# Spacing out the first two tiles' embedding gathers on the GpSimd queue with timed fills of a scratch buffer

A Trainium2 kernel in raw Bass, reviewed for correctness before it was run.

## The reference

~~~python
import numpy as np
import jax
import jax.numpy as jnp
def _softmax(x, axis=-1):
    return jax.nn.softmax(x, axis=axis)
def _gelu(x):
    return jax.nn.gelu(x, approximate=True)
def _silu(x):
    return jax.nn.silu(x)
def _sigmoid(x):
    return jax.nn.sigmoid(x)
def _layernorm(x, axis=-1, eps=1e-05):
    m = jnp.mean(x, axis=axis, keepdims=True)
    v = jnp.var(x, axis=axis, keepdims=True)
    return (x - m) / jnp.sqrt(v + eps)
def _scatter_add(tgt, idx, src, axis=0):
    return tgt.at[idx].add(src)
def _segment_sum(src, seg, n):
    return jax.ops.segment_sum(src, seg, n)
kernel_name = 'mk_dlrm_tower_d1_rec_r8_7f3dee'
def setup_inputs(seed: int=0):
    np.random.seed(seed)
    _w = jnp.asarray
    def _rec_inputs():
        import jax
        import jax.numpy as jnp
        _tk = jax.random.key(seed)
        ids = jnp.stack([jax.random.randint(jax.random.fold_in(_tk, 200 + f), (2048,), 0, v, jnp.int32) for f, v in enumerate([125000, 1000, 12500, 1000, 1000, 1250, 12500, 1250, 12500, 1000, 12500, 1000, 1250, 1250, 12500, 1250, 1250, 1000, 1000, 1250, 1250, 12500, 12500, 1250, 1250, 12500])], axis=1)
        tbl_0 = 0.05 * jax.random.normal(jax.random.fold_in(_tk, 500 + 0), (125000, 128), jnp.float32)
        tbl_1 = 0.05 * jax.random.normal(jax.random.fold_in(_tk, 500 + 1), (1000, 128), jnp.float32)
        tbl_2 = 0.05 * jax.random.normal(jax.random.fold_in(_tk, 500 + 2), (12500, 128), jnp.float32)
        tbl_3 = 0.05 * jax.random.normal(jax.random.fold_in(_tk, 500 + 3), (1000, 128), jnp.float32)
        tbl_4 = 0.05 * jax.random.normal(jax.random.fold_in(_tk, 500 + 4), (1000, 128), jnp.float32)
        tbl_5 = 0.05 * jax.random.normal(jax.random.fold_in(_tk, 500 + 5), (1250, 128), jnp.float32)
        tbl_6 = 0.05 * jax.random.normal(jax.random.fold_in(_tk, 500 + 6), (12500, 128), jnp.float32)
        tbl_7 = 0.05 * jax.random.normal(jax.random.fold_in(_tk, 500 + 7), (1250, 128), jnp.float32)
        tbl_8 = 0.05 * jax.random.normal(jax.random.fold_in(_tk, 500 + 8), (12500, 128), jnp.float32)
        tbl_9 = 0.05 * jax.random.normal(jax.random.fold_in(_tk, 500 + 9), (1000, 128), jnp.float32)
        tbl_10 = 0.05 * jax.random.normal(jax.random.fold_in(_tk, 500 + 10), (12500, 128), jnp.float32)
        tbl_11 = 0.05 * jax.random.normal(jax.random.fold_in(_tk, 500 + 11), (1000, 128), jnp.float32)
        tbl_12 = 0.05 * jax.random.normal(jax.random.fold_in(_tk, 500 + 12), (1250, 128), jnp.float32)
        tbl_13 = 0.05 * jax.random.normal(jax.random.fold_in(_tk, 500 + 13), (1250, 128), jnp.float32)
        tbl_14 = 0.05 * jax.random.normal(jax.random.fold_in(_tk, 500 + 14), (12500, 128), jnp.float32)
        tbl_15 = 0.05 * jax.random.normal(jax.random.fold_in(_tk, 500 + 15), (1250, 128), jnp.float32)
        tbl_16 = 0.05 * jax.random.normal(jax.random.fold_in(_tk, 500 + 16), (1250, 128), jnp.float32)
        tbl_17 = 0.05 * jax.random.normal(jax.random.fold_in(_tk, 500 + 17), (1000, 128), jnp.float32)
        tbl_18 = 0.05 * jax.random.normal(jax.random.fold_in(_tk, 500 + 18), (1000, 128), jnp.float32)
        tbl_19 = 0.05 * jax.random.normal(jax.random.fold_in(_tk, 500 + 19), (1250, 128), jnp.float32)
        tbl_20 = 0.05 * jax.random.normal(jax.random.fold_in(_tk, 500 + 20), (1250, 128), jnp.float32)
        tbl_21 = 0.05 * jax.random.normal(jax.random.fold_in(_tk, 500 + 21), (12500, 128), jnp.float32)
        tbl_22 = 0.05 * jax.random.normal(jax.random.fold_in(_tk, 500 + 22), (12500, 128), jnp.float32)
        tbl_23 = 0.05 * jax.random.normal(jax.random.fold_in(_tk, 500 + 23), (1250, 128), jnp.float32)
        tbl_24 = 0.05 * jax.random.normal(jax.random.fold_in(_tk, 500 + 24), (1250, 128), jnp.float32)
        tbl_25 = 0.05 * jax.random.normal(jax.random.fold_in(_tk, 500 + 25), (12500, 128), jnp.float32)
        _rk = jax.random.fold_in(_tk, 7)
        r_dense_features = -0.000292821 + 1.00034 * jax.random.normal(jax.random.fold_in(_rk, 101), (2048, 128), jnp.float32)
        W_top1 = 0.0405887 * jax.random.normal(jax.random.fold_in(_tk, 801), (607, 512), jnp.float32)
        W_top2 = 0.0441942 * jax.random.normal(jax.random.fold_in(_tk, 802), (512, 256), jnp.float32)
        W_top3 = 0.0625 * jax.random.normal(jax.random.fold_in(_tk, 803), (256, 1), jnp.float32)
        b_top1 = jnp.zeros((512,), jnp.float32)
        b_top2 = jnp.zeros((256,), jnp.float32)
        return (r_dense_features, ids, tbl_0, tbl_1, tbl_2, tbl_3, tbl_4, tbl_5, tbl_6, tbl_7, tbl_8, tbl_9, tbl_10, tbl_11, tbl_12, tbl_13, tbl_14, tbl_15, tbl_16, tbl_17, tbl_18, tbl_19, tbl_20, tbl_21, tbl_22, tbl_23, tbl_24, tbl_25, W_top1, b_top1, W_top2, b_top2, W_top3)
    r_dense_features, ids, tbl_0, tbl_1, tbl_2, tbl_3, tbl_4, tbl_5, tbl_6, tbl_7, tbl_8, tbl_9, tbl_10, tbl_11, tbl_12, tbl_13, tbl_14, tbl_15, tbl_16, tbl_17, tbl_18, tbl_19, tbl_20, tbl_21, tbl_22, tbl_23, tbl_24, tbl_25, W_top1, b_top1, W_top2, b_top2, W_top3 = _rec_inputs()
    def _L0_rec_setup():
        import jax, jax.numpy as jnp
        import numpy as np
        F = 26
        _TRIU_I, _TRIU_J = np.triu_indices(F + 1, k=1)
        key = jax.random.key(seed)
        k1, k2 = jax.random.split(key)
        B, D = (4096, 128)
        dense_features = jax.random.normal(k1, (B, D), dtype=jnp.float32)
        sparse_features = jax.random.normal(k2, (B, F, D), dtype=jnp.float32)
        return {'dense_features': dense_features, 'sparse_features': sparse_features}
    _L0_rec_all = _L0_rec_setup()
    _L0_rec_in = {k: v for k, v in _L0_rec_all.items() if k in ()}
    del _L0_rec_all
    return {'r_dense_features': r_dense_features, 'ids': ids, 'tbl_0': tbl_0, 'tbl_1': tbl_1, 'tbl_2': tbl_2, 'tbl_3': tbl_3, 'tbl_4': tbl_4, 'tbl_5': tbl_5, 'tbl_6': tbl_6, 'tbl_7': tbl_7, 'tbl_8': tbl_8, 'tbl_9': tbl_9, 'tbl_10': tbl_10, 'tbl_11': tbl_11, 'tbl_12': tbl_12, 'tbl_13': tbl_13, 'tbl_14': tbl_14, 'tbl_15': tbl_15, 'tbl_16': tbl_16, 'tbl_17': tbl_17, 'tbl_18': tbl_18, 'tbl_19': tbl_19, 'tbl_20': tbl_20, 'tbl_21': tbl_21, 'tbl_22': tbl_22, 'tbl_23': tbl_23, 'tbl_24': tbl_24, 'tbl_25': tbl_25, 'W_top1': W_top1, 'b_top1': b_top1, 'W_top2': W_top2, 'b_top2': b_top2, 'W_top3': W_top3}
def reference(r_dense_features, ids, tbl_0, tbl_1, tbl_2, tbl_3, tbl_4, tbl_5, tbl_6, tbl_7, tbl_8, tbl_9, tbl_10, tbl_11, tbl_12, tbl_13, tbl_14, tbl_15, tbl_16, tbl_17, tbl_18, tbl_19, tbl_20, tbl_21, tbl_22, tbl_23, tbl_24, tbl_25, W_top1, b_top1, W_top2, b_top2, W_top3):
    import jax
    import jax.numpy as jnp
    def _L0_rec_ref(dense_features, sparse_features):
        import jax, jax.numpy as jnp
        import numpy as np
        F = 26
        _TRIU_I, _TRIU_J = np.triu_indices(F + 1, k=1)
        combined = jnp.concatenate([dense_features[:, None, :], sparse_features], axis=1)
        interactions = jnp.einsum('bfd,bgd->bfg', combined, combined)
        interactions_flat = interactions[:, _TRIU_I, _TRIU_J]
        return jnp.concatenate([dense_features, interactions_flat], axis=1)
    e = jnp.stack([tbl_0[ids[:, 0]], tbl_1[ids[:, 1]], tbl_2[ids[:, 2]], tbl_3[ids[:, 3]], tbl_4[ids[:, 4]], tbl_5[ids[:, 5]], tbl_6[ids[:, 6]], tbl_7[ids[:, 7]], tbl_8[ids[:, 8]], tbl_9[ids[:, 9]], tbl_10[ids[:, 10]], tbl_11[ids[:, 11]], tbl_12[ids[:, 12]], tbl_13[ids[:, 13]], tbl_14[ids[:, 14]], tbl_15[ids[:, 15]], tbl_16[ids[:, 16]], tbl_17[ids[:, 17]], tbl_18[ids[:, 18]], tbl_19[ids[:, 19]], tbl_20[ids[:, 20]], tbl_21[ids[:, 21]], tbl_22[ids[:, 22]], tbl_23[ids[:, 23]], tbl_24[ids[:, 24]], tbl_25[ids[:, 25]]], axis=1)
    z = _L0_rec_ref(r_dense_features, e)
    z = z.reshape(z.shape[0], -1)
    h = jnp.concatenate([z, r_dense_features], axis=1)
    h = jnp.maximum(h @ W_top1 + b_top1, 0.0)
    h = jnp.maximum(h @ W_top2 + b_top2, 0.0)
    y = h @ W_top3
    return y
_drawn_inputs = setup_inputs
def setup_inputs(seed=0):
    import zlib
    import numpy as np
    out = dict(_drawn_inputs(seed))
    spreads = {'b_top1': (0.0, 0.1), 'b_top2': (0.0, 0.1)}
    factors = {}
    for name, (base, spread) in spreads.items():
        noise = np.random.default_rng([zlib.crc32(name.encode()), seed]).standard_normal(out[name].shape)
        drawn = base * np.exp(spread * noise) if base else spread * noise
        out[name] = jnp.asarray(drawn.astype(out[name].dtype))
    for name, factor in factors.items():
        out[name] = (out[name] * factor).astype(out[name].dtype)
    return out
~~~

## The kernel before

This version passed the check below.

~~~python
import concourse.bass as bass
from concourse import mybir
from contextlib import ExitStack
P = 128
TABLES = 26
F = TABLES + 1
HALF = F // 2
QUAD = 32
QUADS = P // QUAD
GROUP = 4
LOOKED_UP = 10
GATHERED = TABLES - LOOKED_UP
GROUPS = -(-GATHERED // GROUP)
LOOK_GROUPS = -(-LOOKED_UP // 2)
COLS = 4
DENSE_PAIRS = 4
COL_LOADS = -(-LOOKED_UP // COLS)
LOOK_FIRST = 3
SLOTS = 3
EARLY = 3
PACE_LEAD = 0.7
PIECES = 8
FLIP_BANKS = 3
MARK_CHUNKS = 28
FEAT_PITCH = 28
F_PER_CHUNK = 9
CHUNKS = F // F_PER_CHUNK
CHUNK = F_PER_CHUNK * HALF
G_EXT = F + HALF
BANK = 512
def pair_index(i, j):
    return i * F - i * (i + 1) // 2 + (j - i - 1)
def feature_order(table_rows):
    by_size = sorted(range(TABLES), key=lambda t: table_rows[t])
    small = by_size[:LOOKED_UP]
    return [t for t in range(TABLES) if t not in small] + small
def row_chunk(rows):
    return max(r for r in range(1, P + 1) if rows % r == 0)
def tower(nc, dense_columns, ids_by_sample, ids_in_pairs, row_numbers, tables, small_rows, eye, w1_pairs, w1, b1,
          w2, b2, w3, out):
    fp32, fp32r, i32 = mybir.dt.float32, mybir.dt.float32r, mybir.dt.int32
    ALU = mybir.AluOpType
    ACT = mybir.ActivationFunctionType
    batch, H1, H2 = dense_columns.shape[1], w1.shape[1], w2.shape[1]
    tiles = batch // P
    pairs = tiles // 2
    H1C, H2C = H1 // P, H2 // P
    PAIRS = F * (F - 1) // 2
    order = feature_order([t.shape[0] for t in tables])
    small = [tables[t] for t in order[GATHERED:]]
    R = [row_chunk(t.shape[0]) for t in small]
    N_CHUNKS = [t.shape[0] // r for t, r in zip(small, R)]
    MAX_CHUNKS = max(N_CHUNKS)
    FIRST_CHUNK = [sum(N_CHUNKS[:s]) for s in range(LOOKED_UP)]
    HALVES = 2 * LOOKED_UP
    SIZES = [n // 2 for n in N_CHUNKS for _ in range(2)]
    MARKS_AT = []
    for size in SIZES:
        at = MARKS_AT[-1] + SIZES[len(MARKS_AT) - 1] if MARKS_AT else 0
        MARKS_AT.append(at if at + size <= MARK_CHUNKS else 0)
    def marks_meet(g, h):
        a, b = MARKS_AT[g], MARKS_AT[h]
        return a < b + SIZES[h] and b < a + SIZES[g]
    MARKS_BACK = [min(back for back in range(1, HALVES + 1) if marks_meet((h - back) % HALVES, h))
                  for h in range(HALVES)]
    AHEAD = max(h for h in range(1, HALVES + 1) if sum(SIZES[:h]) <= MARK_CHUNKS)
    assert H1C == GROUPS == 4 and H2C == 2 and PIECES == 2 * GROUPS
    ctx = ExitStack()
    with ctx:
        def sb(name, shape, dt=fp32):
            return ctx.enter_context(nc.sbuf_tensor(name, shape, dt))
        def pb(name, shape):
            return ctx.enter_context(nc.psum_tensor(name, shape, fp32))
        def sem(name):
            return ctx.enter_context(nc.semaphore(name))
        idx = sb("idx", [P, tiles, TABLES], i32)
        dense_sb = sb("dense_sb", [P, DENSE_PAIRS, 2 * P])
        emb = sb("emb", [P, SLOTS, GATHERED * P])
        hi = [sb(f"hi_{s}", [P, N_CHUNKS[s], P], fp32r) for s in range(LOOKED_UP)]
        lo = [sb(f"lo_{s}", [P, N_CHUNKS[s], P], fp32r) for s in range(LOOKED_UP)]
        row_no = sb("row_no", [P, LOOKED_UP, MAX_CHUNKS])
        id_cols = sb("id_cols", [P, LOOKED_UP, 2 * P], mybir.dt.int16)
        marks = sb("marks", [P, MARK_CHUNKS, 2 * P], fp32r)
        ident = sb("ident", [P, P])
        feats = sb("feats", [P, 2, P, FEAT_PITCH])
        dots = sb("dots", [P, G_EXT * QUAD])
        pair_dots = sb("pair_dots", [P, F, HALF])
        xT = sb("xT", [P, CHUNKS, 2, P])
        w1p_sb = sb("w1p_sb", [P, CHUNKS, H1])
        w1d_sb = sb("w1d_sb", [P, H1])
        w2_sb = sb("w2_sb", [P, H1C, H2])
        w3_sb = sb("w3_sb", [P, H2C])
        b1_sb = sb("b1_sb", [P, H1C])
        b2_sb = sb("b2_sb", [P, H2C])
        hT = sb("hT", [P, H1C + H2C, 2 * P])
        y_sb = sb("y_sb", [1, 2 * P])
        h1T, h2T = hT[:, 0:H1C, :], hT[:, H1C:H1C + H2C, :]
        IN_FEATS = 5
        whole = feats[:, :, :, :].rearrange("d u p f -> d (u p f)")
        places = [whole[:, MAX_CHUNKS * P * s:MAX_CHUNKS * P * (s + 1)].rearrange("p (c d) -> p c d", d=P)
                  for s in range(IN_FEATS)]
        places += [dots[:, :].rearrange("p (c d) -> p c d", d=P),
                   w2_sb[:, :, :].rearrange("p c (u d) -> p (c u) d", d=P),
                   hT[:, :, :].rearrange("p c (u d) -> p (c u) d", d=P),
                   w1p_sb[:, :, :].rearrange("p c (u d) -> p (c u) d", d=P)]
        PLACES = len(places)
        w1b_sb = xT[:, :, :, :].rearrange("p c u s -> p (c u s)")[:, 0:H1]
        def place(s):
            return s if s < PLACES else (IN_FEATS, PLACES - 2, PLACES - 1)[s - PLACES]
        def waiting(s):
            return places[place(s)][:, 0:N_CHUNKS[s], :]
        flip_ps = pb("flip_ps", [P, FLIP_BANKS, GROUP, P])
        gram_ps = pb("gram_ps", [P, QUAD, QUAD])
        pairs_ps = pb("pairs_ps", [P, CHUNKS, P])
        mlp_ps = pb("mlp_ps", [P, 2, BANK])
        s_idx = [sem("first_idx_loaded"), sem("idx_loaded")]
        s_ident = sem("ident_loaded")
        s_weights = sem("weights_loaded")
        s_w1_parts = sem("w1_dense_parts_loaded")
        s_raw = [sem(f"raw_table_loaded_{v}") for v in range(PLACES)]
        s_rows = sem("row_numbers_loaded")
        s_cols = [sem(f"id_columns_loaded_{g}") for g in range(COL_LOADS)]
        s_emb = [[sem(f"gathered_{v}_{k}") for k in range(GROUPS)] for v in range(SLOTS)]
        s_dense = [sem(f"dense_loaded_{b}") for b in range(2)]
        s_dense_kept = sem("pairs_dense_kept")
        s_zeroed = sem("gram_psum_zeroed")
        s_hi = sem("tables_hi")
        s_lo = sem("tables_lo")
        s_marked = sem("half_tables_marked")
        s_looked = sem("half_tables_looked_up")
        s_flip = sem("groups_flipped")
        s_kept = [sem("even_tiles_groups_kept"), sem("odd_tiles_groups_kept")]
        s_found = sem("looked_up_groups_kept")
        s_gram = sem("gram_pieces")
        s_blocks = sem("dots_transposed")
        s_unroll = sem("tiles_unrolled")
        s_pairs = sem("tiles_paired")
        s_xT = sem("tiles_in_xT")
        s_w1d = sem("w1_dense_summed")
        s_mm = sem("mlp_products")
        s_act = sem("mlp_activations")
        s_out = sem("out_stored")
        block = ctx.enter_context(nc.Block())
        def features_in(k):
            return range(1 + GROUP * k, 1 + min(GROUP * (k + 1), GATHERED))
        def columns_in(g):
            return slice(COLS * g, min(COLS * (g + 1), LOOKED_UP))
        def looked_in(k):
            return range(2 * k, min(2 * k + 2, LOOKED_UP))
        turns = []
        for i in range(pairs):
            early = LOOK_FIRST
            turns += [("look", i, k) for k in range(early)]
            turns += [("flip", 2 * i, k) for k in range(GROUPS)] if i < EARLY else []
            turns += [("look", i, k) for k in range(early, LOOK_GROUPS)]
            turns += [("flip", 2 * i + 1, k) for k in range(GROUPS)]
            turns += [("flip", 2 * i + 2, k) for k in range(GROUPS)] if EARLY <= i + 1 < pairs else []
        turn_of = {what: m for m, what in enumerate(turns)}
        def turn_look(i, k):
            return turn_of["look", i, k]
        def turn_flip(t, k):
            return turn_of["flip", t, k]
        emptied_by = {turn_look(i, k): (s_found, LOOK_GROUPS * i + k + 1)
                      for i in range(pairs) for k in range(LOOK_GROUPS)}
        emptied_by |= {turn_flip(t, k): (s_kept[t % 2], GROUPS * (t // 2) + k + 1)
                       for t in range(tiles) for k in range(GROUPS)}
        STEPS = H1C + H2C + 1
        def places_of(i):
            def looks(h):
                return s_looked, HALVES * i + h + 1, 1.15
            def part_of_layers(q):
                return [(s_mm, STEPS * (i - 1) + q + 1, 1.9)] if i else []
            def piece(t, part):
                return s_gram, PIECES * t + part + 1, 0.4
            def flips(t, k):
                return [(s_flip, GROUPS * t + k + 1, 0.7)] if t % 2 or EARLY <= t // 2 < pairs else []
            even, odd, following = 2 * i, 2 * i + 1, 2 * i + 2
            places = [looks(h) for h in range(HALVES)] + part_of_layers(0)
            for k in range(GROUPS):
                places += [piece(even, 2 * k)] + flips(odd, k) + [piece(even, 2 * k + 1)] + part_of_layers(k + 1)
            places += [piece(odd, 0)] + flips(following, 0) + [piece(odd, 1)] + flips(following, 1)
            places += [piece(odd, 2), piece(odd, 3)] + part_of_layers(H1C + 1) + [piece(odd, 4)]
            places += flips(following, 2) + [piece(odd, 5)] + flips(following, 3) + [piece(odd, 6)]
            return places + part_of_layers(H1C + H2C) + [piece(odd, 7)]
        reached = []
        for i in range(pairs):
            spent, whole_pair = 0, sum(place[2] for place in places_of(i))
            for signal, value, length in places_of(i):
                spent += length
                reached.append((i + spent / whole_pair, signal, value))
        def pace(t, n):
            due = (GATHERED * t + n) / (2 * GATHERED) - PACE_LEAD
            behind = [place[1:] for place in reached if place[0] <= due]
            return behind[-1] if behind else None
        @block.sync
        def _(sp):
            def load_columns(i, of, g=0):
                sp.dma_start(id_cols[:, of, :], ids_in_pairs[i:i + 1, of, :].broadcast_to(
                    [P, of.stop - of.start, 2 * P])).then_inc(s_cols[g], 16)
            def load_table(s):
                sp.dma_start(waiting(s), small_rows[:, FIRST_CHUNK[s]:FIRST_CHUNK[s] + N_CHUNKS[s], :]
                             ).then_inc(s_raw[place(s)], 16)
            def load_dense(i, n):
                sp.dma_start(dense_sb[:, i % DENSE_PAIRS:i % DENSE_PAIRS + n, :],
                             dense_columns[:, 2 * P * i:2 * P * (i + n)].rearrange("d (i n) -> d i n", i=n)
                             ).then_inc(s_dense[i // 2 % 2], 16)
            def store(i):
                sp.wait_ge(s_act, STEPS * (i + 1))
                sp.dma_start(out[2 * P * i:2 * P * (i + 1), :].rearrange("p o -> o p"),
                             y_sb[:, :]).then_inc(s_out, 16)
            sp.dma_start(idx[:, 0, :], ids_by_sample[:, 0, :]).then_inc(s_idx[0], 16)
            load_columns(0, columns_in(0))
            load_table(0)
            sp.dma_start(row_no[:, :, :], row_numbers).then_inc(s_rows, 16)
            load_table(1)
            sp.dma_start(idx[:, 1:tiles, :], ids_by_sample[:, 1:tiles, :]).then_inc(s_idx[1], 16)
            sp.dma_start(ident[:, :], eye).then_inc(s_ident, 16)
            for s in range(2, LOOKED_UP):
                if s % COLS == 0:
                    load_columns(0, columns_in(s // COLS), s // COLS)
                if s == PLACES:
                    load_dense(0, 2)
                    load_dense(2, 2)
                    sp.dma_start(w1d_sb[:, :], w1[0:P, :]).then_inc(s_w1_parts, 16)
                    sp.dma_start(w1b_sb, w1[P + PAIRS:2 * P + PAIRS, :]).then_inc(s_w1_parts, 16)
                if s >= PLACES:
                    sp.wait_ge(s_lo, place(s) + 1)
                load_table(s)
            sp.dma_start(w3_sb[:, :], w3).then_inc(s_weights, 16)
            sp.dma_start(b1_sb[:, :], b1).then_inc(s_weights, 16)
            sp.dma_start(b2_sb[:, :], b2).then_inc(s_weights, 16)
            sp.wait_ge(s_lo, LOOKED_UP)
            sp.dma_start(w2_sb[:, :, :], w2.rearrange("(c p) n -> p c n", p=P)).then_inc(s_weights, 16)
            sp.dma_start(w1p_sb[0:CHUNK, :, :], w1_pairs).then_inc(s_weights, 16)
            for i in range(1, pairs):
                sp.wait_ge(s_marked, HALVES * i)
                load_columns(i, slice(0, LOOKED_UP))
                if i >= 2:
                    store(i - 2)
                if DENSE_PAIRS <= i + 1 < pairs and i % 2:
                    sp.wait_ge(s_mm, STEPS * (i + 2 - DENSE_PAIRS) + H1C)
                    load_dense(i + 1, 2)
            store(pairs - 2)
            store(pairs - 1)
            sp.wait_ge(s_out, 16 * pairs)
        @block.gpsimd
        def _(pool):
            for t in range(tiles):
                v = t % SLOTS
                if t < 2:
                    pool.wait_ge(s_idx[t], 16)
                for k in range(GROUPS):
                    if t >= SLOTS:
                        pool.wait_ge(s_flip, GROUPS * (t - SLOTS) + k + 1)
                    for f in features_in(k):
                        if pace(t, f - 1):
                            pool.wait_ge(*pace(t, f - 1))
                        nc.gpsimd.indirect_dma_start(
                            emb[:, v, (f - 1) * P:f * P], None, tables[order[f - 1]][:, :],
                            bass.IndirectOffsetOnAxis(ap=idx[:, t, order[f - 1]:order[f - 1] + 1], axis=0),
                        ).then_inc(s_emb[v][k], 16)
        @block.tensor
        def _(pe):
            def await_bank(m):
                if m >= FLIP_BANKS:
                    pe.wait_ge(*emptied_by[m - FLIP_BANKS])
            def flip(t, k):
                v, m = t % SLOTS, turn_flip(t, k)
                await_bank(m)
                pe.wait_ge(s_emb[v][k], 16 * len(features_in(k)) * (t // SLOTS + 1))
                for f in features_in(k):
                    last = nc.tensor.transpose(flip_ps[:, m % FLIP_BANKS, (f - 1) % GROUP, :], emb[:, v, (f - 1) * P:f * P],
                                               ident[:, :])
                last.then_inc(s_flip, 1)
            def look_up(i, k):
                m = turn_look(i, k)
                await_bank(m)
                for s in looked_in(k):
                    half = N_CHUNKS[s] // 2
                    if i == 0:
                        pe.wait_ge(s_lo, s + 1)
                    for x in range(2):
                        h = 2 * s + x
                        pe.wait_ge(s_marked, HALVES * i + h + 1)
                        for c in range(half):
                            for part in (hi, lo):
                                last = nc.tensor.matmul(
                                    flip_ps[:, m % FLIP_BANKS, 2 * (s % 2):2 * (s % 2) + 2, :],
                                    part[s][0:R[s], half * x + c, :],
                                    marks[0:R[s], MARKS_AT[h] + c, :],
                                    start=(x == 0 and c == 0 and part is hi),
                                    stop=(x == 1 and c == half - 1 and part is lo))
                        last.then_inc(s_looked, 1)
            def gram(t, part):
                u = t % 2
                if part == 0:
                    pe.wait_ge(s_kept[u], GROUPS * (t // 2 + 1))
                    pe.wait_ge(s_found, LOOK_GROUPS * (t // 2 + 1))
                    pe.wait_ge(s_dense_kept, t // 2 + 1)
                    if t:
                        pe.wait_ge(s_blocks, 2 * t)
                for n in range(QUAD // PIECES * part, QUAD // PIECES * (part + 1)):
                    for j in range(QUADS):
                        row = feats[:, u, QUAD * j + n, 0:F]
                        last = nc.tensor.matmul(gram_ps[QUAD * j:QUAD * j + F, n, 0:F], row, row,
                                                start=True, stop=True)
                last.then_inc(s_gram, 1)
            def pair_rows(t):
                pe.wait_ge(s_unroll, t + 1)
                if t:
                    pe.wait_ge(s_xT, t)
                rows = pair_dots[:, :, :].rearrange("p f k -> p (f k)")
                for c in range(CHUNKS):
                    last = nc.tensor.transpose(pairs_ps[0:CHUNK, c, :], rows[:, CHUNK * c:CHUNK * (c + 1)],
                                               ident[:, :])
                last.then_inc(s_pairs, 1)
            def layer(i, q):
                bank = mlp_ps[:, q % 2, 0:2 * P]
                if q == 0:
                    pe.wait_ge(s_xT, 2 * i + 2)
                if q != 1 and (i or q):
                    pe.wait_ge(s_act, STEPS * i + max(q - 1, 0))
                if q < H1C:
                    for c in range(CHUNKS):
                        nc.tensor.matmul(bank, w1p_sb[0:CHUNK, c, q * P:(q + 1) * P],
                                         xT[0:CHUNK, c, :, :], start=(c == 0), stop=False)
                    last = nc.tensor.matmul(bank, w1d_sb[:, q * P:(q + 1) * P],
                                            dense_sb[:, i % DENSE_PAIRS, :], start=False, stop=True)
                else:
                    for c in range(H1C):
                        if q == H1C:
                            pe.wait_ge(s_act, STEPS * i + c + 1)
                        last = nc.tensor.matmul(bank, w2_sb[:, c, (q - H1C) * P:(q - H1C + 1) * P],
                                                h1T[:, c, :], start=(c == 0), stop=(c == H1C - 1))
                last.then_inc(s_mm, 1)
            def third_layer(i):
                for c in range(H2C):
                    pe.wait_ge(s_act, STEPS * i + H1C + c + 1)
                    last = nc.tensor.matmul(mlp_ps[0:1, 0, 0:2 * P], w3_sb[:, c:c + 1], h2T[:, c, :],
                                            start=(c == 0), stop=(c == H2C - 1))
                last.then_inc(s_mm, 1)
            def looking_up(i, groups=range(LOOK_GROUPS)):
                for k in groups:
                    look_up(i, k)
                    if i and k == 1:
                        pair_rows(2 * i - 1)
            def grams(t, part):
                gram(t, part)
                flip(t + 1, part // 2)
                gram(t, part + 1)
            def even_gram(i):
                layer(i - 1, 0)
                for k in range(GROUPS):
                    gram(2 * i, 2 * k)
                    flip(2 * i + 1, k)
                    gram(2 * i, 2 * k + 1)
                    if k + 1 < H1C:
                        layer(i - 1, k + 1)
            def odd_gram(i):
                def next_flip(k):
                    if i + 1 >= EARLY:
                        flip(2 * i + 2, k)
                layer(i - 1, H1C)
                gram(2 * i + 1, 0)
                next_flip(0)
                gram(2 * i + 1, 1)
                next_flip(1)
                gram(2 * i + 1, 2)
                pair_rows(2 * i)
                gram(2 * i + 1, 3)
                layer(i - 1, H1C + 1)
                gram(2 * i + 1, 4)
                next_flip(2)
                gram(2 * i + 1, 5)
                next_flip(3)
                gram(2 * i + 1, 6)
                third_layer(i - 1)
                gram(2 * i + 1, 7)
            pe.wait_ge(s_zeroed, 1)
            last = pairs - 1
            for i in range(pairs):
                looking_up(i, range(LOOK_FIRST))
                if i == 0:
                    pe.wait_ge(s_ident, 16)
                if i < EARLY:
                    for k in range(GROUPS):
                        flip(2 * i, k)
                looking_up(i, range(LOOK_FIRST, LOOK_GROUPS))
                if i == 0:
                    for part in range(0, PIECES, 2):
                        grams(0, part)
                    for part in range(PIECES):
                        gram(1, part)
                    pair_rows(0)
                    continue
                if i == 1:
                    pe.wait_ge(s_weights, 16 * 5)
                    pe.wait_ge(s_w1d, 1)
                even_gram(i)
                if i < last:
                    odd_gram(i)
            layer(last - 1, H1C)
            for part in range(PIECES):
                gram(tiles - 1, part)
                if part == 3:
                    pair_rows(tiles - 2)
            layer(last - 1, H1C + 1)
            pair_rows(tiles - 1)
            third_layer(last - 1)
            for q in range(H1C + H2C):
                layer(last, q)
            third_layer(last)
        def keep_flipped(engine, copy, t, k):
            u, m, n = t % 2, turn_flip(t, k), len(features_in(k))
            engine.wait_ge(s_flip, GROUPS * t + k + 1)
            copy(feats[:, u, :, 1 + GROUP * k:1 + GROUP * k + n],
                 flip_ps[:, m % FLIP_BANKS, 0:n, :].rearrange("d f p -> d p f")).then_inc(s_kept[u], 1)
        @block.vector
        def _(dve):
            def lay_out(t):
                dve.wait_ge(s_gram, PIECES * (t + 1))
                if t:
                    dve.wait_ge(s_unroll, t)
                for g0, n in ((0, F), (F, HALF)):
                    nc.vector.transpose(
                        dots[:, g0 * QUAD:(g0 + n) * QUAD].rearrange("p (g f) -> p g f", f=QUAD),
                        gram_ps[:, :, 0:n].rearrange("p n g -> p g n")).then_inc(s_blocks, 1)
                dve.wait_ge(s_blocks, 2 * (t + 1))
                if t:
                    dve.wait_ge(s_pairs, t)
                src = bass.AP(tensor=dots, offset=QUAD, ap=[[G_EXT * QUAD, P], [QUAD + 1, F], [QUAD, HALF]])
                nc.vector.tensor_copy(pair_dots[:, :, :], src).then_inc(s_unroll, 1)
            def mark(i, h):
                s, x = h // 2, h % 2
                half = N_CHUNKS[s] // 2
                if h == 0 or i == 0 and h % (2 * COLS) == 0:
                    dve.wait_ge(s_cols[s // COLS], 16 * (i + 1))
                g = HALVES * i + h
                if g >= MARKS_BACK[h]:
                    dve.wait_ge(s_looked, g - MARKS_BACK[h] + 1)
                for c in range(half):
                    last = nc.vector.tensor_scalar(
                        marks[0:R[s], MARKS_AT[h] + c, :], id_cols[0:R[s], s, :],
                        row_no[0:R[s], s, half * x + c:half * x + c + 1], None, ALU.is_equal)
                last.then_inc(s_marked, 1)
            def split_lo(s):
                dve.wait_ge(s_hi, s + 1)
                nc.vector.tensor_tensor(lo[s][0:R[s], :, :], waiting(s)[0:R[s], :, :], hi[s][0:R[s], :, :].bitcast(fp32),
                                        ALU.subtract).then_inc(s_lo, 1)
            nc.vector.memset(gram_ps[:, :, :], 0.0).then_inc(s_zeroed, 1)
            for s in range(LOOKED_UP):
                split_lo(s)
                if s == 0:
                    dve.wait_ge(s_rows, 16)
                mark(0, 2 * s)
                mark(0, 2 * s + 1)
            dve.wait_ge(s_w1_parts, 16 * 2)
            nc.vector.tensor_tensor(w1d_sb[:, :], w1d_sb[:, :], w1b_sb, ALU.add).then_inc(s_w1d, 1)
            for h in range(4):
                mark(1, h)
            lay_out(0)
            for i in range(1, pairs):
                lay_out(2 * i - 1)
                for h in range(4 if i == 1 else AHEAD, HALVES):
                    mark(i, h)
                lay_out(2 * i)
                if i + 1 < pairs:
                    for h in range(AHEAD):
                        mark(i + 1, h)
            lay_out(tiles - 1)
        @block.scalar
        def _(act):
            def keep(t, k):
                keep_flipped(act, nc.scalar.copy, t, k)
            def keep_looked(i, k):
                m, f, n = turn_look(i, k), 1 + GATHERED + 2 * k, len(looked_in(k))
                act.wait_ge(s_looked, 2 * (LOOKED_UP * i + looked_in(k)[-1] + 1))
                nc.scalar.copy(feats[:, :, :, f:f + n].rearrange("d u p f -> d f u p"),
                               flip_ps[:, m % FLIP_BANKS, 0:2 * n, :].rearrange("d (f u) p -> d f u p", u=2)
                               ).then_inc(s_found, 1)
            def keep_dense(i):
                act.wait_ge(s_dense[i // 2 % 2], 16 * (i // DENSE_PAIRS + 1))
                if i:
                    act.wait_ge(s_gram, PIECES * 2 * i)
                nc.scalar.copy(feats[:, :, :, 0], dense_sb[:, i % DENSE_PAIRS, :].rearrange(
                    "d (u p) -> d u p", u=2)).then_inc(s_dense_kept, 1)
            def keep_pairs(t):
                if t >= 2:
                    act.wait_ge(s_mm, STEPS * (t // 2 - 1) + H1C)
                act.wait_ge(s_pairs, t + 1)
                nc.scalar.copy(xT[0:CHUNK, :, t % 2, :], pairs_ps[0:CHUNK, :, :]).then_inc(s_xT, 1)
            def activate(i, chunks):
                for q in chunks:
                    act.wait_ge(s_mm, STEPS * i + q + 1)
                    h, b, c = (h1T, b1_sb, q) if q < H1C else (h2T, b2_sb, q - H1C)
                    nc.scalar.activation(h[:, c, :], mlp_ps[:, q % 2, 0:2 * P], ACT.Relu,
                                         bias=b[:, c:c + 1]).then_inc(s_act, 1)
            def keep_y(i):
                act.wait_ge(s_mm, STEPS * (i + 1))
                if i:
                    act.wait_ge(s_out, 16 * i)
                nc.scalar.copy(y_sb[:, :], mlp_ps[0:1, 0, 0:2 * P]).then_inc(s_act, 1)
            def keep_lookups(i, groups):
                for k in groups:
                    keep_looked(i, k)
                    if i and k == 0:
                        keep_dense(i)
                    if i and k == 1:
                        keep_pairs(2 * i - 1)
            def keep_all(t, groups=range(GROUPS)):
                for k in groups:
                    keep(t, k)
            for s in range(LOOKED_UP):
                act.wait_ge(s_raw[place(s)], 16 * (1 if s < PLACES else 2))
                nc.scalar.copy(hi[s][0:R[s], :, :], waiting(s)[0:R[s], :, :]).then_inc(s_hi, 1)
                if s == IN_FEATS + 1:
                    act.wait_ge(s_lo, IN_FEATS)
                    keep_looked(0, 0)
                if s == IN_FEATS + 3:
                    keep_looked(0, 1)
            keep_looked(0, 2)
            keep_dense(0)
            for i in range(pairs):
                if i:
                    keep_lookups(i, range(LOOK_FIRST))
                if i < EARLY:
                    keep_all(2 * i)
                keep_lookups(i, range(LOOK_FIRST, LOOK_GROUPS))
                if i == 0:
                    keep_all(1)
                    keep_pairs(0)
                    continue
                if i == 1:
                    act.wait_ge(s_weights, 16 * 5)
                for k in range(GROUPS):
                    activate(i - 1, range(k, k + 1))
                    keep_all(2 * i + 1, range(k, k + 1))
                activate(i - 1, range(H1C, H1C + 1))
                if i + 1 < pairs:
                    if i + 1 >= EARLY:
                        keep_all(2 * i + 2, range(0, 2))
                    keep_pairs(2 * i)
                    activate(i - 1, range(H1C + 1, H1C + H2C))
                    if i + 1 >= EARLY:
                        keep_all(2 * i + 2, range(2, GROUPS))
                    keep_y(i - 1)
            keep_pairs(tiles - 2)
            activate(pairs - 2, range(H1C + 1, H1C + H2C))
            keep_pairs(tiles - 1)
            keep_y(pairs - 2)
            activate(pairs - 1, range(H1C + H2C))
            keep_y(pairs - 1)
def kernel(**inputs):
    import numpy as np
    import concourse.bacc as bacc
    from concourse.bass_utils import run_bass_kernel_spmd
    nc = bacc.Bacc("TRN2", target_bir_lowering=False, num_devices=1)
    arrays = {}
    def dram(name, a):
        a = np.ascontiguousarray(a)
        arrays[name] = a
        return nc.dram_tensor(name, a.shape, mybir.dt.from_np(a.dtype), kind="ExternalInput").ap()
    dense = np.asarray(inputs["r_dense_features"])
    ids_a = np.asarray(inputs["ids"])
    tables = [dram(f"tbl_{f}", inputs[f"tbl_{f}"]) for f in range(TABLES)]
    order = feature_order([t.shape[0] for t in tables])
    small = order[GATHERED:]
    tiles = dense.shape[0] // P
    ids_by_sample = dram("ids_by_sample", ids_a.reshape(tiles, P, TABLES).transpose(1, 0, 2))
    ids_in_pairs = np.ascontiguousarray(ids_a[:, small].reshape(tiles // 2, 2 * P, LOOKED_UP).transpose(0, 2, 1))
    ids_in_pairs = ids_in_pairs.view(np.int16)[:, :, ::2]
    n_chunks = np.array([tables[t].shape[0] // row_chunk(tables[t].shape[0]) for t in small])
    chunk = np.arange(n_chunks.max())
    row_numbers = (np.arange(P)[:, None, None] * n_chunks[:, None] + chunk).astype(np.float32)
    w1 = np.asarray(inputs["W_top1"])
    place = [0] + [t + 1 for t in order]
    rows = np.empty((F_PER_CHUNK, HALF, CHUNKS), np.int64)
    for f in range(F):
        for k in range(1, HALF + 1):
            i, j = sorted((place[f], place[(f + k) % F]))
            rows[f % F_PER_CHUNK, k - 1, f // F_PER_CHUNK] = P + pair_index(i, j)
    w1_pairs = w1[rows.reshape(CHUNK, CHUNKS)]
    small_rows = np.zeros((P, n_chunks.sum(), P), np.float32)
    for s, t in enumerate(small):
        rows_of = np.asarray(inputs[f"tbl_{t}"]).reshape(-1, n_chunks[s], P)
        small_rows[0:len(rows_of), n_chunks[:s].sum():n_chunks[:s + 1].sum(), :] = rows_of
    def columns(a):
        return np.asarray(a).reshape(-1, P).T
    out = nc.dram_tensor("out_y", (dense.shape[0], 1), mybir.dt.float32, kind="ExternalOutput").ap()
    tower(nc, dram("dense_columns", dense.T), ids_by_sample, dram("ids_in_pairs", ids_in_pairs), dram("row_numbers", row_numbers), tables,
          dram("small_rows", small_rows), dram("eye", np.eye(P, dtype=np.float32)), dram("w1_pairs", w1_pairs),
          dram("w1", w1), dram("b1", columns(inputs["b_top1"])), dram("w2", inputs["W_top2"]),
          dram("b2", columns(inputs["b_top2"])), dram("w3", columns(inputs["W_top3"])), out)
    r = run_bass_kernel_spmd(nc, [arrays], core_ids=[0])
    return r.results[0]["out_y"]
~~~

## The change

The 32 indirect gathers of tiles 0 and 1 are issued at the start, while the small tables, ids and row numbers are still loading. The change spreads them out so that the start-up loads are not crowded by a burst of gathers on the shared DMA engines. After each of these gathers GpSimd fills a 384-column scratch tile, `pause`, and the next gather waits until that fill has finished, counted on the new semaphore `s_paused`. From tile 2 on, the existing `pace` waits alone set the rhythm.

~~~diff
--- before.py
+++ after.py
@@ -18,8 +18,9 @@
 LOOK_FIRST = 3
 SLOTS = 3
 EARLY = 3
 PACE_LEAD = 0.7
+PAUSE_FIRST = 384
 PIECES = 8
 FLIP_BANKS = 3
 MARK_CHUNKS = 28
 FEAT_PITCH = 28
@@ -81,8 +82,9 @@
         row_no = sb("row_no", [P, LOOKED_UP, MAX_CHUNKS])
         id_cols = sb("id_cols", [P, LOOKED_UP, 2 * P], mybir.dt.int16)
         marks = sb("marks", [P, MARK_CHUNKS, 2 * P], fp32r)
         ident = sb("ident", [P, P])
+        pause = sb("pause", [P, PAUSE_FIRST])
         feats = sb("feats", [P, 2, P, FEAT_PITCH])
         dots = sb("dots", [P, G_EXT * QUAD])
         pair_dots = sb("pair_dots", [P, F, HALF])
         xT = sb("xT", [P, CHUNKS, 2, P])
@@ -113,8 +115,9 @@
         gram_ps = pb("gram_ps", [P, QUAD, QUAD])
         pairs_ps = pb("pairs_ps", [P, CHUNKS, P])
         mlp_ps = pb("mlp_ps", [P, 2, BANK])
         s_idx = [sem("first_idx_loaded"), sem("idx_loaded")]
+        s_paused = sem("pauses_over")
         s_ident = sem("ident_loaded")
         s_weights = sem("weights_loaded")
         s_w1_parts = sem("w1_dense_parts_loaded")
         s_raw = [sem(f"raw_table_loaded_{v}") for v in range(PLACES)]
@@ -254,12 +257,16 @@
                         pool.wait_ge(s_flip, GROUPS * (t - SLOTS) + k + 1)
                     for f in features_in(k):
                         if pace(t, f - 1):
                             pool.wait_ge(*pace(t, f - 1))
+                        if t < 2 and (t, f) != (0, 1):
+                            pool.wait_ge(s_paused, GATHERED * t + f - 1)
                         nc.gpsimd.indirect_dma_start(
                             emb[:, v, (f - 1) * P:f * P], None, tables[order[f - 1]][:, :],
                             bass.IndirectOffsetOnAxis(ap=idx[:, t, order[f - 1]:order[f - 1] + 1], axis=0),
                         ).then_inc(s_emb[v][k], 16)
+                        if t < 2:
+                            nc.gpsimd.memset(pause[:, :], 0.0).then_inc(s_paused, 1)
         @block.tensor
         def _(pe):
             def await_bank(m):
                 if m >= FLIP_BANKS:
~~~

## The check

The check is the build for the chip, then a run in the instruction-level simulator with its race detector on. The run must end, and the outputs must be finite and agree with the reference within bounds. The ways it can end:

A. it passes
B. a data race: two accesses to the same memory (SBUF, PSUM or DRAM) that nothing orders, a PSUM bank conflict among them
C. a semaphore race: a wait that different increments can meet, or an increment or clear that is not ordered with a wait and can change what the wait sees
D. deadlock or hang: instructions wait on each other for ever, whether the build finds the cycle, the simulator stops, or the run times out
E. NaN or inf turns up in an output or on the way
F. wrong values: finite, but they differ from the reference by more than the check allows
G. a read of memory that was never written or still holds another tile's data, or an access out of bounds
H. the build refuses the kernel: no space, an operand or instruction that the hardware rules do not allow, or a check of the builder such as low-precision accumulation
I. the chip stops the program with an error

## The review, before the run

The change adds one SBUF tensor, one semaphore, 32 GpSimd memsets and 31 waits. No operand of existing work changes, so the questions are counts, the order of accesses to `pause`, new wait cycles, and space.

**Counts on `s_paused`.** `GATHERED` is 26 - 10 = 16 and `GROUPS` is 4. `features_in(k)` gives 1-4, 5-8, 9-12 and 13-16, so f runs from 1 to 16 in order.
- Before gather (t, f), exactly 16t + (f - 1) memsets have been issued. The wait is `GATHERED * t + f - 1`, the same number.
- (0, 1) would wait for 0 and is skipped. (0, 2) waits for 1, (1, 1) for 16 and (1, 16) for 31.
- The 32nd increment is never awaited, and nothing needs it.
- The only incrementer is the memset, by 1, with at most one outstanding. No wait can be met by a different increment, and nothing clears the semaphore.

**`pause`.** Only the memsets write it and nothing reads it. Two memsets in a row are a write after write on one engine. The later one is issued after the wait for the earlier one's completion, since that wait precedes the gather between them. The pair is therefore ordered by semaphore, not only by queue order. `pause` is its own allocation and no view in `places` covers it.

**Deadlock.** Each new wait names a memset that stands earlier in the same queue, and that memset depends on nothing further. Waits on other semaphores keep their order. For t = 0, `pace` is None because 15/32 - 0.7 is negative. For t = 1 it starts at n = 7 and names pair 0's first table lookups. Their path runs through `s_lo`, `s_marked` and the bank emptying of `keep_looked`, none of which needs tile 1's gathers. The turn order puts three lookups first, then the flip of tile 0, whose gathers come earlier in the pool queue. The pauses add time and no cross-engine edge.

**Gather slots and ids.** For t < 2 the slots v = 0 and 1 are fresh, and `s_idx[t]` is still awaited before the first gather of each tile. Reuse from t = 3 keeps its wait on `s_flip`. `s_emb[v][k]` still collects four increments of 16 per trip, and `flip` waits for 64 per trip. Later gathers do not let any consumer start sooner.

**Port sharing.** GpSimd's memset and VectorE's two-port modes exclude each other, as the Trainium skill's SBUF page states. That costs time and orders no data, so values cannot move.

**Memset operand.** It is a [128, 384] fp32 tile in SBUF with a full contiguous access pattern, on an engine that supports memset. It does not touch PSUM.

**SBUF space, the least trusted place.** The ten smallest tables are seven of 1000 rows (8 chunks of 125) and three of 1250 (10 chunks), 86 chunks in all. Bytes per partition:
- `hi` and `lo`: 88,064
- `marks` and `feats`: 28,672 each
- `emb`: 24,576
- `hT` and `w1p_sb`: 6,144 each
- `id_cols` and `dots`: 5,120 each
- `dense_sb` and `w2_sb`: 4,096 each
- `xT`: 3,072
- `w1d_sb`: 2,048
- `idx`: 1,664
- `pair_dots`: 1,404
- `y_sb`: 1,024
- `ident`: 512
- `row_no`: 400
- `w3_sb`, `b1_sb` and `b2_sb`: 32 together

The old total is 210,860. `pause` adds 1,536, making 212,396. Rounding each tensor up to 32 bytes adds 84, giving 212,480. The same SBUF page gives 224 KiB less 16 KiB of descriptor scratch, which is 212,992. About 512 bytes remain. Even rounding to 128 bytes gives 212,864, which is still below 212,992. A few small builder constants should fit under the finer rounding. A larger hidden reservation would make the build refuse the kernel.

**Semaphores.** About 55 are in use after the change, against the 256 on the core, of which some are reserved.

**Numerics.** These are untouched: same gathers, same matmuls, same order of sums.

Chances: A 91%, B 1.5%, C 0.5%, D 1.5%, E 0.3%, F 0.7%, G 0.5%, H 3.5%, I 0.5%.

Forecast: A

## The result

The version passed the check. It also gave the right result on a Trainium2 chip.

## An earlier try

An earlier version of this change failed with a data race:

~~~text
RaceCondition: Single-core race (core 0)
WRITE(pause) without proper synchronization with prior op WRITE(pause) which is Pool instruction #6, but this WRITE is only synchronized with Pool instructions through #4.
Prior Instruction I-121 :  PL Memset out=[dt.float32@pause_set:[[384, 128], [1, 384]]] mode=Const constant=0 
Current Instruction I-125 :  PL Memset out=[dt.float32@pause_set:[[384, 128], [1, 384]]] mode=Const constant=0 
~~~

From that version to this one:

~~~diff
--- before.py
+++ after.py
@@ -116,6 +116,7 @@
         pairs_ps = pb("pairs_ps", [P, CHUNKS, P])
         mlp_ps = pb("mlp_ps", [P, 2, BANK])
         s_idx = [sem("first_idx_loaded"), sem("idx_loaded")]
+        s_paused = sem("pauses_over")
         s_ident = sem("ident_loaded")
         s_weights = sem("weights_loaded")
         s_w1_parts = sem("w1_dense_parts_loaded")
@@ -257,12 +258,14 @@
                     for f in features_in(k):
                         if pace(t, f - 1):
                             pool.wait_ge(*pace(t, f - 1))
+                        if t < 2 and (t, f) != (0, 1):
+                            pool.wait_ge(s_paused, GATHERED * t + f - 1)
                         nc.gpsimd.indirect_dma_start(
                             emb[:, v, (f - 1) * P:f * P], None, tables[order[f - 1]][:, :],
                             bass.IndirectOffsetOnAxis(ap=idx[:, t, order[f - 1]:order[f - 1] + 1], axis=0),
                         ).then_inc(s_emb[v][k], 16)
                         if t < 2:
-                            nc.gpsimd.memset(pause[:, :], 0.0)
+                            nc.gpsimd.memset(pause[:, :], 0.0).then_inc(s_paused, 1)
         @block.tensor
         def _(pe):
             def await_bank(m):
~~~

## Which parts matter

Each of these was run through the same check:

- the change without its part at lines 258 to 258 (from `nc.gpsimd.indirect_dma_start(`) of the kernel before: failed with a data race ("RaceCondition: Single-core race (core 0) / WRITE(pause) without proper synchronization with prior op WRITE(pause) which is Pool instruction #6, but this WRITE is only synchronized with Pool instructions through #4. / Prior Instruction I-121 :  PL Memset out=[dt.float32@pause_set:[[384, 128], [1, 384]]] mode=Const constant=0  update:S[pauses_over]++1")
- the change without its part at lines 262 to 262 (from `@block.tensor`) of the kernel before: deadlocked ("DeadlockException: Deadlock detected! / simulate(): machine quiescent with 36 timeline(s) still parked — deadlock: /   core 0 I-123: parked on SemWait { wait: SyncWait { sync_type: semaphore, id: 102, ant_name: Some("pauses_over"), wait_mode: sem_ge_imm, wait_value: Some(1), wait_reg: None }, receive_overhead_ns: 8 }")

## Why

**Writes of `pause`.** This is the place that decides the result. All 32 memsets write the same [128, 384] tile and nothing reads it, so the only hazard is write after write on one engine.

Each memset carries `.then_inc(s_paused, 1)`. Before the next gather of tiles 0 and 1 GpSimd runs `pool.wait_ge(s_paused, GATHERED * t + f - 1)`. The next memset stands after that gather in the same queue, so it comes behind a wait on its predecessor's completion.

Two runs fix this.
- The earlier try had neither wait nor increment, and failed with "WRITE(pause) without proper synchronization with prior op WRITE(pause)".
- The run that kept the increment and dropped the wait failed with the same race, its message now showing `update:S[pauses_over]++1`.

So for this pair the detector accepted neither GpSimd queue order alone nor an increment that nobody awaits. The wait is what orders the pair.

**The count.** `features_in(k)` covers f = 1 to 16 in order, so 16t + f - 1 memsets stand before gather (t, f). The wait asks for exactly that many: 1 at (0, 2), 16 at (1, 1), 31 at (1, 16). The first gather is exempt through `(t, f) != (0, 1)`.

A value one lower would leave the latest memset unordered. A value one higher would ask for an increment that comes later in the same queue. Neither was run.

**No new cycle.** In code order each memset (the holder) comes first, and the wait for its increment (the waiter), which every memset but the last has, stands right before the next gather in the same queue. The memset waits for nothing later.

The run without the memset shows the other case. The wait with value 1, which by the count stands before gather (0, 2), has nothing before it that increments `s_paused`. It stayed "parked on SemWait" with 36 timelines parked.

**Slower gathers and `pace`.** The pauses delay the gathers of tiles 0 and 1 and may hold back what queues behind them, but they change no count: consumers of those gathers still wait for `s_emb[v][k]` to reach 64. For tile 1 `pace` names `s_looked` values from 1 to 7.

Those lookup halves lie in the first two lookup groups. PE runs these before the first flip. They are turns below `FLIP_BANKS`, so `await_bank` does not hold them. Seven halves of four chunks fill the 28 chunks of `marks` exactly, so none of them waits for a marks slot to come free. They need no gathered rows, and GpSimd cannot end up waiting on itself through PE.

**Space.** `pause` adds 1,536 bytes per partition to 210,860. The skill's SBUF page leaves about 212,992 usable, so the margin is thin. The build accepted it.

**What is not settled.** No run shows whether the pauses save time. No run shows how much SBUF the builder had left. The two race messages speak of Pool instructions #6 and #4, and nothing shown explains how far the detector lets sync reach without the wait. No run shows whether the unordered memsets could do harm on a chip.

## On a chip

This version also gave the right result on a Trainium2 chip, so its correctness there rests on a run shown. The Trainium skill's "GPSIMD Engine Reference" says consecutive Pool instructions are no barrier between cores, but its measured hazard is a read of another core's partitions. Whether the earlier try's unordered fills of a tile that nothing reads would go wrong on a chip is therefore left open.

## The review in hindsight

The forecast was right. The deciding step was "The later one is issued after the wait for the earlier one's completion", with the remark that the pair is ordered "by semaphore, not only by queue order". The earlier try and the run without the wait both fail exactly when that order is missing. The matching of counts, 16t + (f - 1) on both sides, is also what keeps the waits satisfiable.

Two details are wrong. For tile 1 the review says `pace` "starts at n = 7". At n = 7 the due point is 23/32 - 0.7 = 0.019. The first entry of `reached` for pair 0 lies at 1.15/32.2 = 0.036, so `behind` is empty and `pace` still returns None. The first wait comes at n = 8, on `s_looked` value 1. The review also brought in "the bank emptying of `keep_looked`". The halves that tile 1 waits for are in turns 0 and 1, below `FLIP_BANKS`, so no bank wait touches them. Both slips leave the conclusion standing, because the real dependencies are fewer than those the review allowed for.

## What to carry to other kernels

When an instruction is added only for its delay, treat its scratch output as a real buffer. In the runs shown, repeated GpSimd fills of one tile needed a completion semaphore awaited between them, so look for one. An increment without a wait still failed as a race, and a wait whose increment was removed deadlocked, so check the two as a pair and count increments before each wait over every trip. Add the scratch tile's bytes to the SBUF total as well.
